# A change to a kernel

A Trainium2 kernel in Tile. Each change is traced through the code before it is run; then its result is given, and at the end why.

## The inputs

The reference program's inputs, by name, type and shape:

~~~text
x: float32 [32, 128, 512]
cond_1024: float32 [32, 512]
L0_cond_ln_g: float32 [512]
L0_cond_ln_b: float32 [512]
L0_cond_Wg: float32 [512, 512]
L0_cond_bg: float32 [512]
L0_cond_Wb: float32 [512, 512]
L0_cond_bb: float32 [512]
L0_cond_Wqkv: float32 [1536, 512]
L0_cond_bqkv: float32 [1536]
L0_cond_Wp: float32 [512, 512]
L0_cond_bp: float32 [512]
L0_cond_W1: float32 [2048, 512]
L0_cond_b1: float32 [2048]
L0_cond_W2: float32 [512, 2048]
L0_cond_b2: float32 [512]
L1_cond_norm1_w: float32 [512]
L1_cond_film1_w: float32 [512, 1024]
L1_cond_film1_b: float32 [1024]
L1_cond_q_w: float32 [512, 512]
L1_cond_q_b: float32 [512]
L1_cond_k_w: float32 [512, 512]
L1_cond_k_b: float32 [512]
L1_cond_v_w: float32 [512, 512]
L1_cond_v_b: float32 [512]
L1_cond_proj_w: float32 [512, 512]
L1_cond_proj_b: float32 [512]
L1_cond_norm2_w: float32 [512]
L1_cond_film2_w: float32 [512, 1024]
L1_cond_film2_b: float32 [1024]
L1_cond_mlp_w1: float32 [512, 2048]
L1_cond_mlp_b1: float32 [2048]
L1_cond_mlp_w2: float32 [2048, 512]
L1_cond_mlp_b2: float32 [512]
~~~

## The kernel

This version passes the check below.

~~~python
from contextlib import ExitStack
import concourse.bass as bass
import concourse.tile as tile
from concourse import mybir
from concourse.bass import ts
from concourse.masks import make_identity
from concourse._compat import with_exitstack
FP = mybir.dt.float32
FR = mybir.dt.float32r
AF = mybir.ActivationFunctionType
ALU = mybir.AluOpType
AX = mybir.AxisListType
B, N, D = 32, 128, 512
P = 128
KC = D // P
HEADS, HD = 16, 32
F = 4 * D
FC = F // P
G = 4
NG = B // G
EPS_LN = 1e-5
EPS_RMS = 1e-6
ISD = float(D) ** -0.5
C_BQ0, C_BK0, C_BV0, C_BK1, C_BV1, C_B1 = range(0, 24, 4)
NCOLS = C_B1 + FC
(R_BG, R_LNG, R_LNB, R_BB, R_SC1, R_SH1, R_N1, R_SC2, R_SH2, R_N2,
 R_BP0, R_BP1, R_B2, R_BQ1) = range(14)
PARTS = ((0, 0), (0, 1), (1, 0))
@with_exitstack
def cond_seq_kernel(ctx: ExitStack, tc, x, condT, wcond, w0, w1, wk1, wm1, wm2, cols, rows, out):
    nc = tc.nc
    ctx.enter_context(nc.allow_non_contiguous_dma(reason="broadcast rows"))
    const = ctx.enter_context(tc.tile_pool(name="const", bufs=1))
    big = ctx.enter_context(tc.tile_pool(name="big", bufs=19))
    dp = ctx.enter_context(tc.tile_pool(name="dp", bufs=6))
    pp = ctx.enter_context(tc.tile_pool(name="pp", bufs=8))
    lp = ctx.enter_context(tc.tile_pool(name="lp", bufs=7))
    sm = ctx.enter_context(tc.tile_pool(name="sm", bufs=4))
    dram = ctx.enter_context(tc.tile_pool(name="dram", bufs=1, space=bass.MemoryType.DRAM))
    ps_mm = ctx.enter_context(tc.tile_pool(name="ps_mm", bufs=2, space=bass.MemoryType.PSUM))
    ps_s = ctx.enter_context(tc.tile_pool(name="ps_s", bufs=2, space=bass.MemoryType.PSUM))
    ps_e = ctx.enter_context(tc.tile_pool(name="ps_e", bufs=4, space=bass.MemoryType.PSUM))
    def mm_tile(name):
        return ps_mm.tile([P, D], FP, tag="mm", name=name)
    def s_tile(name):
        return ps_s.tile([P, D], FP, tag="s", name=name)
    def e_bank(name):
        return ps_e.tile([P, D], FP, tag="e", name=name)
    def w_tile(name, dt=FR, shape=(P, KC, D)):
        return big.tile(list(shape), dt, tag="w", name=name)
    def d_tile(name, dt=FR, shape=(P, 2, D)):
        return dp.tile(list(shape), dt, tag="d", name=name)
    def p_tile(name, dt=FP, shape=(P, D)):
        return pp.tile(list(shape), dt, tag="p", name=name)
    def l_tile(name):
        return lp.tile([P, D], FP, tag="l", name=name)
    def r_tile(name):
        return const.tile([P, D], FP, tag="row", bufs=3, name=name)
    def chunks(t, n=KC):
        return t.rearrange("p (c f) -> p c f", c=n)
    def load(t, src, by=None):
        (by or nc.sync).dma_start(out=t, in_=src)
        return t
    def row_of(r, n=P, make=p_tile):
        t = make(f"row{r}")
        load(t[:n], rows[r].partition_broadcast(n))
        return t
    ident = const.tile([P, P], FP, name="ident")
    make_identity(nc, ident)
    nc.scalar.preload_act_table_set("natural_log_exp_and_others")
    neghalf = const.tile([P, 1], FP, name="neghalf")
    nc.gpsimd.memset(neghalf, -0.5)
    ones = const.tile([P, P], FP, name="ones")
    nc.gpsimd.memset(ones, 1.0)
    col = load(const.tile([P, NCOLS], FP, name="col"), cols)
    cT = load(const.tile([P, KC, B], FP, name="cT"), condT)
    pick = const.tile([P, G, P], FR, name="pick")
    rootd = const.tile([P, HD], FP, name="rootd")
    nc.vector.memset(rootd, float(D) ** 0.5)
    nmx = [const.tile([P, 4, 32], FP, name=f"nmx{j}") for j in range(2)]
    for t in nmx:
        nc.gpsimd.memset(t, 0.0)
    def split_sb(pair, sl, src, eng=None):
        hi, lo = (t[sl] for t in pair)
        nc.vector.tensor_copy(hi, src)
        (eng or nc.gpsimd).tensor_tensor(lo, src, hi.bitcast(FP), ALU.subtract)
    def split_ps(pair, sl, ps):
        hi, lo = (t[sl] for t in pair)
        nc.scalar.copy(hi, ps)
        nc.vector.tensor_tensor(lo, ps, hi.bitcast(FP), ALU.subtract)
    def w_pair(name):
        return w_tile(f"{name}h"), w_tile(f"{name}l")
    def d_pair(name):
        t = d_tile(name)
        return t[:, 0], t[:, 1]
    def load_split(name, src):
        pair = w_pair(name)
        for k in range(KC):
            st = load(p_tile(f"{name}s{k}"), src[:, k])
            split_sb(pair, (slice(None), k), st, nc.vector if k % 2 else nc.gpsimd)
        return pair
    def split_w(pair, raw, k, eng):
        hi, lo = (t[:, k] for t in pair)
        nc.scalar.copy(hi, raw[:, k])
        eng.tensor_tensor(lo, raw[:, k], hi.bitcast(FP), ALU.subtract)
    def sub(pair, *sl):
        return tuple(t[(slice(None), *sl)] for t in pair)
    def mm3(make, terms, done=None):
        calls = [(a[pa], b[pb]) for a, b in terms for pa, pb in PARTS]
        n = len(calls)
        st = {}
        def call(j):
            if j == 0:
                st["ps"] = make()
            nc.tensor.matmul(st["ps"], *calls[j], start=(j == 0), stop=(j == n - 1))
            if j == n - 1 and done:
                done(st["ps"])
        return [lambda j=j: call(j) for j in range(n)]
    def blocks(stream, n):
        def block(j):
            for call in stream[j : j + n]:
                call()
        return [lambda j=j: block(j) for j in range(0, len(stream), n)]
    def run(*streams):
        order = sorted(
            ((j + 0.5) / len(s), i, j) for i, s in enumerate(streams) for j in range(len(s))
        )
        for _, i, j in order:
            streams[i][j]()
    mod = [dram.tile([B, 2, D], FP, name=f"mod{j}") for j in range(3)]
    def cond_l0(wc, rows4, sel4):
        ps, psg = mm_tile("psc"), mm_tile("pscg")
        for q in (0, 96):
            nc.tensor.matmul(ps[q : q + B], sel4[:, q : q + 32], rows4, start=True, stop=False)
        nc.tensor.matmul(psg[:64], sel4[:, 32:96], rows4, start=True, stop=True)
        lng, lnb, a, b = (p_tile(f"c{nm}")[:B] for nm in ("lng", "lnb", "a", "b"))
        nc.scalar.copy(lng, psg[:B])
        nc.scalar.copy(lnb, psg[32 : 32 + B])
        yield
        for k in range(KC):
            for j, q in enumerate((0, 96)):
                nc.tensor.matmul(
                    ps[q : q + B], cT[:, k, :], wc[k // 2][:, 2 * j + k % 2],
                    start=False, stop=(k == KC - 1),
                )
        nc.scalar.copy(b, ps[96 : 96 + B])
        pairs = d_tile("cs")
        def parts(j, t):
            nc.sync.dma_start(out=mod[0][:, j], in_=t)
            nc.vector.tensor_copy(pairs[:B, j], t)
            nc.vector.tensor_tensor(
                pairs[32 : 32 + B, j], t, pairs[:B, j].bitcast(FP), ALU.subtract
            )
        nc.vector.tensor_tensor(a, ps[:B], lng, ALU.mult)
        parts(0, a)
        yield [pairs[: 2 * B, 0]]
        nc.vector.tensor_tensor(lnb, ps[:B], lnb, ALU.mult)
        nc.vector.tensor_tensor(b, b, lnb, ALU.add)
        parts(1, b)
        yield [pairs[: 2 * B, 1]]
    def cond_w(j):
        return load(w_tile(f"wc{j}", FP), wcond[:, j])
    def cond_layer(i, r_sc, r_sh, r_n):
        ws = [cond_w(2 + 2 * i + j) for j in range(2)]
        a = p_tile(f"ca{i}")
        for j, r in enumerate((r_sc, r_sh)):
            load(a[32 * j : 32 * j + 32], rows[r].partition_broadcast(32))
        n = row_of(r_n, B)[:B]
        def work():
            ps = mm_tile(f"psc{i}")
            for k in range(KC):
                for j in range(2):
                    nc.tensor.matmul(
                        ps[32 * j : 32 * j + 32], cT[:, k, :], ws[j][:, k],
                        start=(k == 0), stop=(k == KC - 1),
                    )
            nc.vector.tensor_tensor(a[: 2 * B], ps[: 2 * B], a[: 2 * B], ALU.add)
            nc.vector.scalar_tensor_tensor(a[:B], a[:B], 1.0, n, ALU.add, ALU.mult)
            for j in range(2):
                nc.sync.dma_start(out=mod[1 + i][:, j], in_=a[32 * j : 32 * j + 32])
        return work
    def mod_rows(layer, b):
        t = d_tile(f"mod{layer}_{b}", FP)
        load(
            t.rearrange("p a d -> p (a d)"),
            mod[layer][b].rearrange("a d -> (a d)").partition_broadcast(P),
        )
        return t[:, 0], t[:, 1]
    xs = [[x[ts(b, P), :] for b in range(B)]]
    for n in range(2):
        xs.append([dram.tile([P, D], FP, name=f"xs{n}_{b}") for b in range(B)])
    def load_x(layer, b, tag="x"):
        return load(l_tile(f"{tag}{layer}_{b}"), xs[layer][b])
    def stats_of(name, t, kind):
        st = sm.tile([P, 6], FP, tag="st", name=f"st{name}")
        nc.vector.bn_stats(st, t)
        mv = sm.tile([P, 2], FP, tag="mv", name=f"mv{name}")
        nc.vector.bn_aggr(mv, st)
        v = sm.tile([P, 1], FP, tag="v", name=f"v{name}")
        if kind == "ln":
            nc.vector.tensor_scalar(v, mv[:, 1:2], EPS_LN, None, ALU.add)
        else:
            nc.vector.scalar_tensor_tensor(
                v, mv[:, 0:1], mv[:, 0:1], mv[:, 1:2], ALU.mult, ALU.add
            )
            nc.vector.tensor_scalar(v, v, EPS_RMS, None, ALU.add)
        r = sm.tile([P, 1], FP, tag="r", name=f"r{name}")
        nc.gpsimd.tensor_tensor(r, v, neghalf, ALU.pow)
        return mv[:, 0:1], r
    hs = {}
    def spread(name, parts, b, sel):
        ps = mm_tile(name)
        nc.tensor.matmul(ps, sel[:, b], parts, start=True, stop=True)
        return ps
    class Prep:
        def __init__(self, layer, b, X=None, modulation=None):
            self.layer, self.b, self.name = layer, b, f"n{layer}_{b}"
            self.X = load_x(layer, b) if X is None else X
            self.sc, self.sh = modulation or mod_rows(layer, b)
            if layer == 1 and b % G == 0:
                us1[b // G] = sm.tile([P, G], FP, tag="us", name=f"us{self.name}")
        def stats(self):
            self.m, self.r = stats_of(self.name, self.X, "rms" if self.layer else "ln")
        def first(self):
            self.stats()
            self.scaled()
        def scaled(self):
            m = self.m
            self.h = p_tile(f"h{self.name}")
            if self.layer == 0:
                nc.vector.scalar_tensor_tensor(
                    self.h, self.X, m, self.sc, ALU.subtract, ALU.mult
                )
        def second(self):
            h, r = self.h, self.r
            if self.layer == 0:
                nc.vector.scalar_tensor_tensor(h, h, r, self.sh, ALU.mult, ALU.add)
                return
            nc.vector.scalar_tensor_tensor(h, self.X, r, self.sc, ALU.mult, ALU.mult)
            if self.layer == 2:
                nc.vector.tensor_tensor(h, h, self.sh, ALU.add)
                return
            nc.gpsimd.tensor_tensor(h, h, self.sh, ALU.add)
        def third(self):
            if self.layer != 1:
                return
            g, i = divmod(self.b, G)
            nc.vector.scalar_tensor_tensor(
                self.X, self.h, 1.0, wu, ALU.mult, ALU.mult, accum_out=us1[g][:, i : i + 1]
            )
        def rest(self):
            g, i = divmod(self.b, G)
            if i == 0:
                hs[self.layer, g] = (
                    w_pair(self.name),
                    w_tile(f"{self.name}f", FP) if self.layer == 1 else None,
                )
            pair, full = hs[self.layer, g]
            ps = s_tile(f"pst{self.name}")
            for c in range(KC):
                nc.tensor.transpose(ps[:, ts(c, P)], self.h[:, ts(c, P)], ident)
            sl = (slice(None), slice(None), ts(i, P))
            if self.layer == 1:
                hi, lo = (t[sl] for t in pair)
                nc.scalar.copy(full[sl], chunks(ps))
                nc.scalar.copy(hi, chunks(ps))
                nc.gpsimd.tensor_tensor(lo, full[sl], hi.bitcast(FP), ALU.subtract)
            else:
                split_ps(pair, sl, chunks(ps))
    us1 = {}
    def prep(*a):
        p = Prep(*a)
        p.first()
        p.second()
        p.third()
        return p.rest
    row0 = r_tile("row0")
    wu = r_tile("wu")
    row1 = r_tile("row1")
    W0 = {}
    qk, vs, es, os_, mT = {}, {}, {}, {}, {}
    def weighted(name, w, o):
        acc = p_tile(name)
        nc.vector.tensor_scalar(acc, w[0], col[:, o : o + 1], None, ALU.mult)
        for k in range(1, KC):
            nc.vector.scalar_tensor_tensor(
                acc, w[k], col[:, o + k : o + k + 1], acc, ALU.mult, ALU.add
            )
        return acc
    def over_rows(name, acc):
        ps = mm_tile(name)
        nc.tensor.matmul(ps, ones, acc, start=True, stop=True)
        return ps
    def l0_row(got):
        acc, bp = got
        nc.vector.scalar_tensor_tensor(
            row0, over_rows("psrow0", acc), ISD, bp, ALU.mult, ALU.add
        )
    def values0(b):
        g, i = divmod(b, G)
        hT = hs[0, g][0]
        def done(ps):
            if i == 0:
                vs[g] = w_tile(f"v{g}", FP)
            nc.scalar.copy(vs[g][:, i], ps)
        return mm3(
            lambda: mm_tile(f"psv{b}"),
            [(sub(hT, k, ts(i, P)), sub(W0["v"], k)) for k in range(KC)],
            done,
        )
    def qk0(s):
        g, c = divmod(s, KC)
        hT = hs[0, g][0]
        qk[s] = d_tile(f"qk{s}", FP)
        streams = []
        for a, (nm, bias) in enumerate((("q", C_BQ0), ("k", C_BK0))):
            def done(ps, a=a, bias=bias):
                nc.scalar.activation(
                    qk[s][:, a], ps, AF.Identity, bias=col[:, bias + c : bias + c + 1], scale=1.0
                )
            streams.append(mm3(
                lambda nm=nm: mm_tile(f"ps{nm}{s}"),
                [(sub(W0[nm], k, ts(c, P)), sub(hT, k)) for k in range(KC)],
                done,
            ))
        return streams
    def energies(s):
        banks = [e_bank(f"pse{s}_{r}") for r in range(4)]
        q, k = qk[s][:, 0], qk[s][:, 1]
        def call(i, r):
            nc.tensor.matmul(
                banks[r][:, ts(i, P)],
                q[32 * r : 32 * r + 32, ts(i, P)],
                k[32 * r : 32 * r + 32, ts(i, P)],
                start=True, stop=True,
            )
        run([lambda i=i, r=r: call(i, r) for i in range(G) for r in range(4)])
        t = nmx[s % 2]
        nm = sm.tile([P, 4, G], FP, tag="nm", name=f"nm{s}")
        for r in range(4):
            nc.vector.tensor_reduce(nm[:, r], chunks(banks[r]), AX.X, ALU.max, negate=True)
        nc.vector.tensor_copy(t[:, :, :G].bitcast(FR), nm)
        nc.vector.tensor_tensor(t[:, :, G : 2 * G], nm, t[:, :, :G], ALU.subtract)
    def maxima(s):
        ps = e_bank(f"psm{s}")[:, :P]
        nc.tensor.transpose(ps, nmx[s % 2].rearrange("p r j -> p (r j)"), ident)
        mT[s] = sm.tile([P, P], FR, tag="mT", name=f"mT{s}", bufs=2)
        nc.scalar.copy(mT[s], ps)
    def exponentials(s):
        banks = [e_bank(f"pst{s}_{r}") for r in range(4)]
        q, k = qk[s][:, 0], qk[s][:, 1]
        for i in range(G):
            for r in range(4):
                rr = slice(32 * r, 32 * r + 32)
                nc.tensor.matmul(
                    banks[r][:, ts(i, P)], pick[rr, i], mT[s][rr], start=True, stop=False
                )
            for r in range(4):
                rr = slice(32 * r, 32 * r + 32)
                nc.tensor.matmul(
                    banks[r][:, ts(i, P)], k[rr, ts(i, P)], q[rr, ts(i, P)],
                    start=False, stop=True,
                )
        es[s] = []
        for r in range(4):
            e = p_tile(f"e{s}_{r}")
            nc.scalar.activation(e, banks[r], AF.Exp)
            es[s].append(e)
    def heads_out(s):
        g, c = divmod(s, KC)
        e, v = es.pop(s), vs[g]
        if c == 0:
            os_[g] = w_pair(f"o{g}")
        pso, pss = s_tile(f"pso{s}"), s_tile(f"pss{s}")
        for i in range(G):
            for r in range(4):
                rr = slice(32 * r, 32 * r + 32)
                nc.tensor.matmul(
                    pso[rr, ts(i, P)], v[:, i, 32 * (4 * c + r) : 32 * (4 * c + r) + 32],
                    e[r][:, ts(i, P)], start=True, stop=True,
                )
        for r in range(4):
            nc.tensor.matmul(
                pss[32 * r : 32 * r + 32], rootd, e[r], start=True, stop=True
            )
        w = p_tile(f"rs{s}")
        nc.scalar.activation(w, pss, AF.Ln)
        nc.scalar.activation(w, w, AF.Exp, scale=-1.0)
        nc.vector.tensor_tensor(pss, pss, w, ALU.mult)
        nc.vector.tensor_tensor(w, pso, w, ALU.mult)
        nc.vector.scalar_tensor_tensor(w, pss, 2.0, w, ALU.subtract, ALU.mult, reverse0=True)
        hi, lo = (t[:, c] for t in os_[g])
        nc.scalar.copy(hi, w)
        nc.gpsimd.tensor_tensor(lo, w, hi.bitcast(FP), ALU.subtract)
    class End:
        def __init__(self, b):
            self.b = b
            self.X = load_x(0, b, "xe")
            self.sc, self.sh = mod_rows(0, b)
        def bias(self):
            nc.gpsimd.tensor_tensor(self.X, self.X, row0, ALU.add)
        def stream(self):
            g, i = divmod(self.b, G)
            def done(ps):
                self.ps = ps
            return mm3(
                lambda: mm_tile(f"psp{self.b}"),
                [(sub(os_[g], k, ts(i, P)), sub(W0["p"], k)) for k in range(KC)],
                done,
            )
        def add(self):
            nc.vector.tensor_tensor(self.X, self.ps, self.X, ALU.add)
        def first(self):
            X = self.X
            m, self.r = stats_of(f"e{self.b}", X, "ln")
            self.t = p_tile(f"te{self.b}")
            nc.vector.scalar_tensor_tensor(self.t, X, m, self.sc, ALU.subtract, ALU.mult)
            nc.gpsimd.tensor_tensor(X, X, self.sh, ALU.add)
        def second(self):
            X = self.X
            nc.vector.scalar_tensor_tensor(X, self.t, self.r, X, ALU.mult, ALU.add)
            nc.sync.dma_start(out=xs[1][self.b], in_=X)
    cq = const.tile([P, KC], FP, name="cq")
    W1 = {}
    def l1_wu(acc):
        nc.scalar.copy(wu, over_rows("pswu", acc))
    w1d = [dram.tile([P, KC, D], FP, name=f"w1dm{q}") for q in "hl"]
    def l1_m(a, bb):
        banks = [e_bank(f"psm{c}") for c in range(KC)]
        def call(k, c):
            nc.tensor.matmul(
                banks[c], a[k][:, ts(c, P)], bb[k], start=(k == 0), stop=(k == KC - 1)
            )
        def done(c):
            pair = d_pair(f"w1m{c}")
            split_ps(pair, (slice(None),), banks[c])
            for t, q in zip(pair, w1d):
                nc.sync.dma_start(out=q[:, c], in_=t.bitcast(FP))
        return [lambda k=k, c=c: call(k, c) for k in range(KC) for c in range(KC)], done
    def l1_load():
        W1["m"] = w_pair("w1m")
        for t, q in zip(W1["m"], w1d):
            load(t.bitcast(FP), q)
    def l1_vp(a, bb, c):
        if c == 0:
            W1["vp"] = w_pair("w1vp")
        ps = mm_tile(f"psvp{c}")
        for k in range(KC):
            nc.tensor.matmul(ps, a[:, k], bb[k], start=(k == 0), stop=(k == KC - 1))
        split_ps(W1["vp"], (slice(None), c), ps)
    def l1_cq(c):
        w, bq = load(p_tile(f"wk{c}"), wk1[:, c]), row_of(R_BQ1)
        def work():
            nc.vector.scalar_tensor_tensor(
                w, w, 1.0, bq, ALU.mult, ALU.mult, accum_out=cq[:, c : c + 1]
            )
        return work
    def l1_row(got):
        acc, bp = got
        nc.vector.tensor_tensor(row1, over_rows("psrow1", acc), bp, ALU.add)
    Ts, V1, S1 = {}, {}, {}
    def keys1(g):
        hT = hs[1, g][0]
        Ts[g] = w_tile(f"T{g}", FP)
        calls = []
        for c in range(KC):
            def done(ps, c=c):
                nc.scalar.activation(
                    Ts[g][:, c], ps, AF.Identity, bias=cq[:, c : c + 1], scale=1.0
                )
            calls.append(mm3(
                lambda c=c: (e_bank if g or c else mm_tile)(f"psT{g}_{c}"),
                [(sub(W1["m"], k, ts(c, P)), sub(hT, k)) for k in range(KC)],
                done,
            ))
        return calls
    def values1(g):
        hT = hs[1, g][0]
        calls = []
        for i in range(G):
            def done(ps, i=i):
                if i % 2 == 0:
                    V1[g, "t"] = w_tile(f"V{g}_{i}", FR, (P, 2, 2, D))
                t = V1[g, "t"]
                V1[g, i] = t[:, i % 2, 0], t[:, i % 2, 1]
                split_ps(V1[g, i], (slice(None),), ps)
            calls.append(mm3(
                lambda i=i: mm_tile(f"psV{g}_{i}"),
                [(sub(hT, k, ts(i, P)), sub(W1["vp"], k)) for k in range(KC)],
                done,
            ))
        return calls
    def scores1(g):
        full = hs[1, g][1]
        ps = e_bank(f"pss{g}")
        S1[g] = ps
        def call(i, c):
            nc.tensor.matmul(
                ps[:, ts(i, P)], Ts[g][:, c, ts(i, P)], full[:, c, ts(i, P)],
                start=(c == 0), stop=(c == KC - 1),
            )
        return [lambda i=i, c=c: call(i, c) for i in range(G) for c in range(KC)]
    def softmax1(g):
        ps, us = S1[g], us1[g]
        nm = sm.tile([P, G], FP, tag="nm", name=f"nm1_{g}")
        nc.vector.tensor_reduce(nm, chunks(ps), AX.X, ALU.max)
        nc.vector.tensor_tensor(nm, nm, us, ALU.add)
        nc.vector.tensor_tensor(nm, us, nm, ALU.subtract)
        nc.vector.tensor_scalar(nm, nm, ISD, None, ALU.mult)
        total = sm.tile([P, G], FP, tag="total", name=f"total1_{g}")
        e = p_tile(f"e1_{g}")
        for i in range(G):
            nc.scalar.activation(
                e[:, ts(i, P)], ps[:, ts(i, P)], AF.Exp,
                bias=nm[:, i : i + 1], scale=ISD, accum_out=total[:, i : i + 1],
            )
        S1[g] = e, total
    def divided1(g):
        e, total = S1[g]
        inv = sm.tile([P, G], FP, tag="inv", name=f"inv1_{g}")
        nc.vector.reciprocal(inv, total)
        nc.vector.tensor_tensor(
            chunks(e), chunks(e), inv[:, :, None].to_broadcast([P, G, P]), ALU.mult
        )
        S1[g] = e
    def turn1(g):
        e = S1[g]
        pst = s_tile(f"psaT{g}")
        for i in range(G):
            nc.tensor.transpose(pst[:, ts(i, P)], e[:, ts(i, P)], ident)
        aT = d_pair(f"aT{g}")
        split_ps(aT, (slice(None),), pst)
        S1[g] = aT
    class Out:
        def __init__(self, b):
            self.b = b
            self.X = load_x(1, b, "xe")
        def bias(self):
            nc.gpsimd.tensor_tensor(self.X, self.X, row1, ALU.add)
        def stream(self):
            X = self.X
            g, i = divmod(self.b, G)
            def done(ps):
                nc.vector.tensor_tensor(X, ps, X, ALU.add)
                nc.sync.dma_start(out=xs[2][self.b], in_=X)
            return mm3(
                lambda: e_bank(f"pso1_{self.b}"), [(sub(S1[g], ts(i, P)), V1[g, i])], done
            )
    wa, wb = {}, {}
    def layer2(g):
        hT = hs[2, g][0]
        def hidden(f):
            ps = mm_tile(f"psh{g}_{f}")
            run(mm3(
                lambda: ps,
                [(sub(wa[f // 4], k, ts(f % 4, P)), sub(hT, k)) for k in range(KC)],
            ))
            u = p_tile(f"u{g}_{f}")
            nc.scalar.activation(u, ps, AF.Gelu, bias=col[:, C_B1 + f : C_B1 + f + 1], scale=1.0)
            pair = d_pair(f"u{g}_{f}s")
            split_sb(pair, (slice(None),), u, nc.vector)
            return pair
        us = []
        for f in range(3):
            us.append(hidden(f))
            yield
        accs = [e_bank(f"acc{g}_{i}") for i in range(G)]
        for f in range(FC):
            if 3 <= f + 2 < FC:
                us.append(hidden(f + 2))
            between(g, f)
            for i in range(G):
                for j, (pa, pb) in enumerate(PARTS):
                    nc.tensor.matmul(
                        accs[i], us[f][pa][:, ts(i, P)], wb[f // 4][pb][:, f % 4, :],
                        start=(f == 0 and j == 0), stop=(f == FC - 1 and j == len(PARTS) - 1),
                    )
        for i in range(G):
            b = g * G + i
            X = load_x(2, b, "xe")
            nc.gpsimd.tensor_tensor(X, X, row2, ALU.add)
            nc.vector.tensor_tensor(X, accs[i], X, ALU.add)
            nc.sync.dma_start(out=out[ts(b, P), :], in_=X)
    STEPS = KC * NG
    ENGINES = mybir.EngineType
    ordered = {ENGINES.PE, ENGINES.DVE, ENGINES.Activation, ENGINES.Pool}
    def by_chunk(tiles, j):
        return [tiles[k // 2][:, 2 * j + k % 2] for k in range(KC)]
    def load_two(name, src, by=None):
        tiles = [w_tile(f"{name}{h}", FP) for h in range(2)]
        for k in range(KC):
            dst = tiles[k // 2].rearrange("p (j k) d -> p j k d", j=2)[:, :, k % 2]
            load(dst, src[:, :2, k], by)
        return tiles
    raw, L1 = {}, {}
    with tc.manual_schedule(engines=ordered):
        rows4 = p_tile("rows4")[:4]
        load(rows4, rows[R_BG : R_BB + 1])
        wc = load_two("wc", wcond)
        X0 = [load_x(0, i) for i in range(G)]
        sel4 = p_tile("sel4")[:4, :P]
        nc.vector.tensor_copy(
            sel4.rearrange("p (r j) -> p r j", r=4), ident[:4, :4, None].to_broadcast([4, 4, 32])
        )
        sel = p_tile("sel", FR, (P, G, P))[: 2 * B]
        for j in range(2):
            nc.vector.tensor_copy(
                sel[32 * j : 32 * j + B],
                ident[32 * j : 32 * j + B, 32 * j : 32 * j + G, None].to_broadcast([B, G, P]),
            )
        cond = cond_l0(wc, rows4, sel4)
        next(cond)
        w1r = load_two("w1r", w1, nc.scalar)
        l1a, l1b = (by_chunk(w1r, j) for j in range(2))
        for r in range(4):
            rows_r = slice(32 * r, 32 * r + 32)
            nc.vector.tensor_tensor(
                pick[rows_r],
                ident[rows_r, 32 * r : 32 * r + G, None].to_broadcast([32, G, P]),
                ident[rows_r, 32 * r + G : 32 * r + 2 * G, None].to_broadcast([32, G, P]),
                ALU.add,
            )
        preps = [Prep(0, i, X0[i], (None, None)) for i in range(G)]
        parts = next(cond)
        for nm, j in (("q", 0), ("k", 1), ("v", 2)):
            raw[nm] = load(w_tile(f"w0r{nm}", FP), w0[:, j], nc.scalar)
        preps[0].stats()
        parts += next(cond)
        preps[1].stats()
        W0.update({nm: w_pair(f"w0{nm}") for nm in "qk"})
        product, product_end = l1_m(l1a, l1b)
        run(product[:4])
        for i, p in enumerate(preps):
            p.sc, p.sh = (spread(f"spread{i}{j}", parts[j], i, sel) for j in range(2))
            p.scaled()
            p.second()
            if i + 2 < G:
                preps[i + 2].stats()
            run(product[4 + 2 * i : 6 + 2 * i])
            if i:
                preps[i - 1].rest()
            if i == 1:
                for k in range(KC):
                    split_w(W0["q"], raw["q"], k, nc.gpsimd)
        run(product[12:])
        preps[-1].rest()
        for k in range(KC):
            split_w(W0["k"], raw["k"], k, nc.vector)
        first = [Prep(0, G), Prep(0, G + 1)]
        raw["p"] = load(w_tile("w0rp", FP), w0[:, 3])
        W0["v"] = w_pair("w0v")
        for k in range(KC):
            if k % 2 == 0:
                product_end(k)
                product_end(k + 1)
            split_w(W0["v"], raw["v"], k, nc.vector if k == 3 else nc.gpsimd)
        for stream in qk0(0):
            run(stream)
        for p in first:
            p.first()
            p.second()
        run(values0(0))
        run(values0(1))
        first[0].rest()
        for i in range(2, G):
            run(values0(i))
        W0["p"] = w_pair("w0p")
    ready = first[1]
    def l1_chunk(j, c):
        return load(p_tile(f"w1c{j}_{c}", FP, (P, KC, P)), w1[:, j, :, ts(c, P)])
    def row_stage():
        t = load(w_tile("w1r3", FP), w1[:, 3])
        L1[3] = [t[:, k] for k in range(KC)]
    def stage(work, get):
        def begin():
            got = get()
            return lambda: work(got)
        return begin
    extras = {
        0: stage(l1_wu, lambda: weighted("wwu", l1a, C_BK1)),
        1: stage(
            l0_row,
            lambda: (weighted("wrow0", [raw["p"][:, k] for k in range(KC)], C_BV0), row_of(R_BP0)),
        ),
        2: lambda: cond_layer(0, R_SC1, R_SH1, R_N1),
        3: lambda: cond_layer(1, R_SC2, R_SH2, R_N2),
        26: row_stage,
        27: stage(l1_row, lambda: (weighted("wrow1", L1[3], C_BV1), row_of(R_BP1))),
    }
    for c in range(KC):
        extras[8 + 2 * c] = lambda c=c: L1.update(cq=l1_cq(c))
        extras[9 + 2 * c] = lambda: L1["cq"]()
        extras[STEPS - KC + c] = stage(
            lambda a, c=c: l1_vp(a, L1[3], c), lambda c=c: l1_chunk(2, c)
        )
    FIRST1 = STEPS - G - 1
    def coming(s):
        if s + G + 2 < B:
            return Prep(0, s + G + 2)
        return Prep(1, s - FIRST1) if s >= FIRST1 else None
    with tc.manual_schedule(engines=ordered):
        new, end = coming(0), None
        staged = None
        for s in range(STEPS):
            q, k = qk0(s + 1) if s + 1 < STEPS else ([], [])
            energies(s)
            if ready:
                ready.third()
                ready.rest()
            if new:
                new.first()
            if end:
                end.bias()
            run(q)
            if s == STEPS - 1:
                staged()
                staged = None
            maxima(s)
            if end:
                run(end.stream())
                end.add()
                end.first()
            elif staged:
                staged()
                staged = None
            if new:
                new.second()
            exponentials(s)
            if end:
                end.second()
            if s == 0:
                staged = extras[0]()
            if s < KC:
                split_w(W0["p"], raw["p"], s, nc.gpsimd)
            coming_stage = extras[s + 1]() if s + 1 in extras else None
            run(k)
            if s == STEPS - 1:
                K = keys1(0)
                run(K[0])
            heads_out(s)
            ready, new = new, coming(s + 1) if s + 1 < STEPS else None
            end = End(s + 1 - G) if s + 1 >= G else None
            if s + G < B:
                run(values0(s + G))
            if staged:
                staged()
            staged = coming_stage
            if s == STEPS - 2:
                l1_load()
        ends = [end]
        ready.third()
        ready.rest()
        new = Prep(1, G + 1)
        for u in range(3 * G - 1):
            if u % 3 == 0:
                new.first()
                ready, new = new, Prep(1, G + 2 + u // 3)
            elif u % 3 == 1 and u < 9:
                ready.second()
            i, q = divmod(u, 2)
            if i < G and q:
                ends[i].bias()
                run(ends[i].stream())
                ends[i].add()
                ends[i].first()
                if i + 1 < G:
                    ends.append(End((NG - 1) * G + i + 1))
            else:
                if u == 2 * (G - 1):
                    V = values1(0)
                run(K[i + 1] if i + 1 < G else V[max(i - G + 1, u - 2 * G + 1)])
                if 0 < i <= G and not q:
                    ends[i - 1].second()
            if u % 3 == 2 and u < 9:
                ready.third()
                ready.rest()
        def w_piece(name, src, pair, k):
            st = load(p_tile(f"{name}s{k}"), src[:, k])
            split_sb(pair, (slice(None), k), st, nc.vector if k % 2 else nc.gpsimd)
        def preparation(j):
            return Prep(1, j) if j < B else Prep(2, j - B) if j < B + G else None
        for g in range(NG - 1):
            K, V = keys1(g + 1), values1(g + 1)
            outs = []
            run(scores1(g))
            softmax1(g)
            for u in range(2 * G):
                if u < G:
                    outs.append(Out(g * G + u))
                if u % 2 == 0:
                    if ready:
                        ready.second()
                elif new:
                    new.first()
                run(K[u] if u < G else V[u - G])
                if u % 2:
                    if ready:
                        ready.third()
                        ready.rest()
                    ready, new = new, preparation(new.b + (new.layer - 1) * B + 1) if new else None
                if u == 0:
                    divided1(g)
                if u == 1:
                    turn1(g)
                if 1 <= u <= G:
                    outs[u - 1].bias()
                if 3 <= u <= 6:
                    run(outs[u - 3].stream())
                if g == NG - 2:
                    d, src, nm = ((wa, wm1, "a"), (wb, wm2, "b"))[u // G]
                    if u % G == 0:
                        d[0] = w_pair(f"w2{nm}0")
                    w_piece(f"w2{nm}0", src[:, 0], d[0], u % G)
        g = NG - 1
        outs = [Out(g * G + i) for i in range(G)]
        run(scores1(g))
        softmax1(g)
        mlp = layer2(0)
        next(mlp)
        divided1(g)
        next(mlp)
        turn1(g)
        for o in outs:
            o.bias()
        next(mlp)
        for o in outs:
            run(o.stream())
    def ff(q):
        wa[q] = load_split(f"w2a{q}", wm1[:, q])
    def fb(q):
        wb[q] = load_split(f"w2b{q}", wm2[:, q])
    ff(1)
    fb(1)
    row2 = load(r_tile("row2"), rows[R_B2].partition_broadcast(P))
    rest2 = {}
    def between(g, f):
        if g == 0 and f < 8 and f % 2 == 0:
            (ff, fb)[f // 2 % 2](2 + f // 4)
        if g + 1 == NG:
            return
        b = (g + 1) * G
        i, q = divmod(f, 3)
        if i < G and q == 0:
            rest2[i] = prep(2, b + i)
        if i < G and q == 2:
            rest2[i]()
    for g in range(NG):
        for _ in mlp if g == 0 else layer2(g):
            pass
def kernel(**inputs):
    import numpy as np
    import concourse.bacc as bacc
    from concourse.bass_utils import run_bass_kernel_spmd
    a = {k: np.asarray(v) for k, v in inputs.items()}
    def by_parts(*ws):
        w = np.concatenate(ws, axis=1)
        k, m = w.shape
        return w.reshape(k // P, P, m // D, D).transpose(1, 2, 0, 3)
    def chunked(v):
        return v.reshape(-1, P).T
    wqkv = a["L0_cond_Wqkv"].reshape(D, 3, D)
    bqkv = a["L0_cond_bqkv"].reshape(D, 3)
    f1b, f2b = a["L1_cond_film1_b"], a["L1_cond_film2_b"]
    cols = np.concatenate(
        [
            chunked(v)
            for v in (
                bqkv[:, 0], bqkv[:, 1], bqkv[:, 2],
                a["L1_cond_k_b"], a["L1_cond_v_b"], a["L1_cond_mlp_b1"],
            )
        ],
        axis=1,
    )
    rows = np.stack(
        [
            a["L0_cond_bg"], a["L0_cond_ln_g"], a["L0_cond_ln_b"], a["L0_cond_bb"],
            f1b[:D], f1b[D:], a["L1_cond_norm1_w"], f2b[:D], f2b[D:], a["L1_cond_norm2_w"],
            a["L0_cond_bp"], a["L1_cond_proj_b"], a["L1_cond_mlp_b2"], a["L1_cond_q_b"],
        ]
    )
    feeds = {
        "x": a["x"].reshape(B * N, D),
        "condT": a["cond_1024"].reshape(B, KC, P).transpose(2, 1, 0),
        "wcond": by_parts(
            a["L0_cond_Wg"].T, a["L0_cond_Wb"].T, a["L1_cond_film1_w"], a["L1_cond_film2_w"]
        ),
        "w0": by_parts(wqkv[:, 0].T, wqkv[:, 1].T, wqkv[:, 2].T, a["L0_cond_Wp"].T),
        "w1": by_parts(
            a["L1_cond_q_w"].T, a["L1_cond_k_w"].T, a["L1_cond_v_w"].T, a["L1_cond_proj_w"]
        ),
        "wk1": a["L1_cond_k_w"].reshape(KC, P, D).transpose(1, 0, 2),
        "wm1": by_parts(a["L1_cond_mlp_w1"]),
        "wm2": a["L1_cond_mlp_w2"].reshape(4, KC, P, D).transpose(2, 0, 1, 3),
        "cols": cols,
        "rows": rows,
    }
    nc = bacc.Bacc("TRN2", target_bir_lowering=False, num_devices=1, dynamic_dma_scratch_size=4096)
    arrays, args = {}, []
    for name, v in feeds.items():
        v = np.ascontiguousarray(v)
        arrays[f"in_{name}"] = v
        args.append(
            nc.dram_tensor(
                f"in_{name}", v.shape, mybir.dt.from_np(v.dtype), kind="ExternalInput"
            ).ap()
        )
    args.append(nc.dram_tensor("out_dram", (B * N, D), FP, kind="ExternalOutput").ap())
    with tile.TileContext(nc, schedule_with_timeline_sim=True) as tc:
        cond_seq_kernel(tc, *args)
    r = run_bass_kernel_spmd(nc, [arrays], core_ids=[0])
    return r.results[0]["out_dram"].reshape(B, N, D)
~~~

## The check

Each version is built for the chip and then run in the instruction-level simulator with its race detector on. The run must end, and the outputs must be finite and agree with the reference within bounds. A version can fail by a data race, a semaphore race, a deadlock, NaN or inf, wrong values, a read of memory that it has not written, or a refusal by the build. The simulator fills memory that was never written with NaN and refuses most reads of bytes that still belong to an earlier tile. Tile gives a tile its slot at its first write; tiles of one tag take their slots in the order in which the code first writes them, while other ready work may be reordered; a deadlock over slots is found when the kernel is built.

## Change 1, to the kernel above

~~~diff
--- before.py
+++ after.py
@@ -393,10 +393,11 @@
         nc.scalar.copy(hi, w)
         nc.gpsimd.tensor_tensor(lo, w, hi.bitcast(FP), ALU.subtract)
     class End:
-        def __init__(self, b):
+        def __init__(self, b, late=False):
             self.b = b
             self.X = load_x(0, b, "xe")
-            self.sc, self.sh = mod_rows(0, b)
+            if not late:
+                self.sc, self.sh = mod_rows(0, b)
         def bias(self):
             nc.gpsimd.tensor_tensor(self.X, self.X, row0, ALU.add)
         def stream(self):
@@ -410,6 +411,12 @@
             )
         def add(self):
             nc.vector.tensor_tensor(self.X, self.ps, self.X, ALU.add)
+        def put_off(self):
+            self.held = dram.tile([P, D], FP, name=f"held{self.b}")
+            nc.sync.dma_start(out=self.held, in_=self.X)
+        def take_up(self):
+            self.X = load(l_tile(f"xl{self.b}"), self.held)
+            self.sc, self.sh = mod_rows(0, self.b)
         def first(self):
             X = self.X
             m, self.r = stats_of(f"e{self.b}", X, "ln")
@@ -565,37 +572,54 @@
             us.append(hidden(f))
             yield
         accs = [e_bank(f"acc{g}_{i}") for i in range(G)]
+        coming, outs = {}, []
         for f in range(FC):
             if 3 <= f + 2 < FC:
                 us.append(hidden(f + 2))
-            between(g, f)
+            if g == 0:
+                for piece in pieces[f]:
+                    piece()
+            if g + 1 < NG:
+                i, q = divmod(f - 4, 2)
+                if q == 0 and 0 <= i < G:
+                    coming[i] = Prep(2, (g + 1) * G + i)
+                if q == 0 and 0 < i <= G:
+                    coming[i - 1].first()
+                if q == 1 and 0 < i <= G:
+                    coming[i - 1].second()
+            if f >= FC - G:
+                outs.append(load_x(2, g * G + f - FC + G, "xe"))
+            if f == FC - 1:
+                for X in outs:
+                    nc.gpsimd.tensor_tensor(X, X, row2, ALU.add)
             for i in range(G):
                 for j, (pa, pb) in enumerate(PARTS):
                     nc.tensor.matmul(
                         accs[i], us[f][pa][:, ts(i, P)], wb[f // 4][pb][:, f % 4, :],
                         start=(f == 0 and j == 0), stop=(f == FC - 1 and j == len(PARTS) - 1),
                     )
-        for i in range(G):
-            b = g * G + i
-            X = load_x(2, b, "xe")
-            nc.gpsimd.tensor_tensor(X, X, row2, ALU.add)
+                if g + 1 < NG and f >= FC - 2 and i % 2:
+                    coming[(f - FC + 2) * 2 + i // 2].rest()
+        for i, X in enumerate(outs):
             nc.vector.tensor_tensor(X, accs[i], X, ALU.add)
-            nc.sync.dma_start(out=out[ts(b, P), :], in_=X)
+            nc.sync.dma_start(out=out[ts(g * G + i, P), :], in_=X)
     STEPS = KC * NG
     ENGINES = mybir.EngineType
     ordered = {ENGINES.PE, ENGINES.DVE, ENGINES.Activation, ENGINES.Pool}
     def by_chunk(tiles, j):
         return [tiles[k // 2][:, 2 * j + k % 2] for k in range(KC)]
-    def load_two(name, src, by=None):
+    def load_two(name, src):
         tiles = [w_tile(f"{name}{h}", FP) for h in range(2)]
         for k in range(KC):
             dst = tiles[k // 2].rearrange("p (j k) d -> p j k d", j=2)[:, :, k % 2]
-            load(dst, src[:, :2, k], by)
+            load(dst, src[:, :2, k])
         return tiles
     raw, L1 = {}, {}
     with tc.manual_schedule(engines=ordered):
         rows4 = p_tile("rows4")[:4]
         load(rows4, rows[R_BG : R_BB + 1])
+        w1r = load_two("w1r", w1)
+        l1a, l1b = (by_chunk(w1r, j) for j in range(2))
         wc = load_two("wc", wcond)
         X0 = [load_x(0, i) for i in range(G)]
         sel4 = p_tile("sel4")[:4, :P]
@@ -610,8 +634,8 @@
             )
         cond = cond_l0(wc, rows4, sel4)
         next(cond)
-        w1r = load_two("w1r", w1, nc.scalar)
-        l1a, l1b = (by_chunk(w1r, j) for j in range(2))
+        product, product_end = l1_m(l1a, l1b)
+        run(product[:8])
         for r in range(4):
             rows_r = slice(32 * r, 32 * r + 32)
             nc.vector.tensor_tensor(
@@ -628,21 +652,18 @@
         parts += next(cond)
         preps[1].stats()
         W0.update({nm: w_pair(f"w0{nm}") for nm in "qk"})
-        product, product_end = l1_m(l1a, l1b)
-        run(product[:4])
         for i, p in enumerate(preps):
             p.sc, p.sh = (spread(f"spread{i}{j}", parts[j], i, sel) for j in range(2))
             p.scaled()
             p.second()
             if i + 2 < G:
                 preps[i + 2].stats()
-            run(product[4 + 2 * i : 6 + 2 * i])
+            run(product[8 + 2 * i : 10 + 2 * i])
             if i:
                 preps[i - 1].rest()
             if i == 1:
                 for k in range(KC):
                     split_w(W0["q"], raw["q"], k, nc.gpsimd)
-        run(product[12:])
         preps[-1].rest()
         for k in range(KC):
             split_w(W0["k"], raw["k"], k, nc.vector)
@@ -667,7 +688,7 @@
         W0["p"] = w_pair("w0p")
     ready = first[1]
     def l1_chunk(j, c):
-        return load(p_tile(f"w1c{j}_{c}", FP, (P, KC, P)), w1[:, j, :, ts(c, P)])
+        return load(d_tile(f"w1c{j}_{c}", FP, (P, KC, P)), w1[:, j, :, ts(c, P)])
     def row_stage():
         t = load(w_tile("w1r3", FP), w1[:, 3])
         L1[3] = [t[:, k] for k in range(KC)]
@@ -739,7 +760,7 @@
                 run(K[0])
             heads_out(s)
             ready, new = new, coming(s + 1) if s + 1 < STEPS else None
-            end = End(s + 1 - G) if s + 1 >= G else None
+            end = End(s + 1 - G, s + 1 == STEPS) if s + 1 >= G else None
             if s + G < B:
                 run(values0(s + G))
             if staged:
@@ -762,15 +783,13 @@
                 ends[i].bias()
                 run(ends[i].stream())
                 ends[i].add()
-                ends[i].first()
+                ends[i].put_off()
                 if i + 1 < G:
-                    ends.append(End((NG - 1) * G + i + 1))
+                    ends.append(End((NG - 1) * G + i + 1, True))
             else:
                 if u == 2 * (G - 1):
                     V = values1(0)
                 run(K[i + 1] if i + 1 < G else V[max(i - G + 1, u - 2 * G + 1)])
-                if 0 < i <= G and not q:
-                    ends[i - 1].second()
             if u % 3 == 2 and u < 9:
                 ready.third()
                 ready.rest()
@@ -785,8 +804,15 @@
             run(scores1(g))
             softmax1(g)
             for u in range(2 * G):
-                if u < G:
-                    outs.append(Out(g * G + u))
+                if 0 < u <= G:
+                    outs.append(Out(g * G + u - 1))
+                late = ends[g] if g < G else None
+                if late and u == 0:
+                    late.take_up()
+                if late and u == 2:
+                    late.first()
+                if late and u == 4:
+                    late.second()
                 if u % 2 == 0:
                     if ready:
                         ready.second()
@@ -802,8 +828,8 @@
                     divided1(g)
                 if u == 1:
                     turn1(g)
-                if 1 <= u <= G:
-                    outs[u - 1].bias()
+                if 2 <= u <= G + 1:
+                    outs[u - 2].bias()
                 if 3 <= u <= 6:
                     run(outs[u - 3].stream())
                 if g == NG - 2:
@@ -825,28 +851,19 @@
         next(mlp)
         for o in outs:
             run(o.stream())
-    def ff(q):
-        wa[q] = load_split(f"w2a{q}", wm1[:, q])
-    def fb(q):
-        wb[q] = load_split(f"w2b{q}", wm2[:, q])
-    ff(1)
-    fb(1)
-    row2 = load(r_tile("row2"), rows[R_B2].partition_broadcast(P))
-    rest2 = {}
-    def between(g, f):
-        if g == 0 and f < 8 and f % 2 == 0:
-            (ff, fb)[f // 2 % 2](2 + f // 4)
-        if g + 1 == NG:
-            return
-        b = (g + 1) * G
-        i, q = divmod(f, 3)
-        if i < G and q == 0:
-            rest2[i] = prep(2, b + i)
-        if i < G and q == 2:
-            rest2[i]()
-    for g in range(NG):
-        for _ in mlp if g == 0 else layer2(g):
-            pass
+        row2 = load(r_tile("row2"), rows[R_B2].partition_broadcast(P))
+        pieces = [[] for _ in range(FC)]
+        order = [(d, src, nm, q, k) for q in range(1, 4) for d, src, nm in
+                 ((wa, wm1, "a"), (wb, wm2, "b")) for k in range(KC)]
+        def piece(d, src, nm, q, k):
+            if k == 0:
+                d[q] = w_pair(f"w2{nm}{q}")
+            w_piece(f"w2{nm}{q}", src[:, q], d[q], k)
+        for n, args in enumerate(order):
+            pieces[max(0, (n - 1) // 3)].append(lambda args=args: piece(*args))
+        for g in range(NG):
+            for _ in mlp if g == 0 else layer2(g):
+                pass
 def kernel(**inputs):
     import numpy as np
     import concourse.bacc as bacc
~~~

### Trace

1. The hunks, in order.
 - `End.__init__` gets `late`, which skips `mod_rows` (tag "d").
 - `put_off` and `take_up` add DRAM tiles `held{b}` and an "l" tile `xl{b}`.
 - `layer2` gets `coming`, `outs`, `pieces`, early `load_x` and late `rest()` (tags l, d, p, w, s).
 - `load_two` loses `by`; the `w1r` loads move before `wc`.
 - `l1_m` starts earlier, with new slices 8 and `8+2i:10+2i` (four "e" banks).
 - `l1_chunk` moves from tag "p" to tag "d".
 - The last four `End`s are put off to the layer 1 loop at `u` 0, 2 and 4.
 - `Out` creation and bias shift by one `u`.
 - The final section enters `manual_schedule`; `between`, `ff` and `fb` give way to `pieces`.

2. Start of the kernel. `product` has 4*4 = 16 calls. `run(product[:8])` issues k=0,1. Then i=0..3 issue 8:10, 10:12, 12:14 and 14:16. All 16 run before `product_end(0)`, and each bank sees `start` at k=0 and `stop` at k=3. Does another "e" tile need a slot meanwhile? `cond_l0` and `spread` take `mm_tile`, `rest` takes `s_tile`, and the first other "e" user is `energies(0)`, after all `product_end` calls. Separate banks also keep the open groups from clearing each other's bits. `w1r` is loaded by `load_two` before `by_chunk` is read. In "w" only the order of `w1r` and `wc` changes.

3. `l1_chunk` in "d", six slots. Chunk c is loaded in step 27+c, after `exponentials(s)`. In step s, when `run(q)` writes `qk[s+1]`, the live tiles are `qk[s]`, the mod of `new`, the mod of `end` and `chunk(s)`: the fifth slot is taken. At the load of chunk s+1, `qk[s]` and both mods are dead (`exponentials`, `new.second`, `end.first`), so `qk[s+1]`, `chunk(s)` and the new chunk make 3, and the next two mods make 5. At s=31 `staged()` reads chunk 3. A chunk is 4*128*4 = 2048 bytes, below the 4096 of the tag, so the pool does not grow.

4. Put-off ends. In the step s=31, `End(28, True)` is made; `End(27)` still has its mods. In the u loop, u=1,3,5,7 give i=0..3: `bias`, `stream`, `add`, `put_off`, and 29, 30, 31 are appended with `late` True. So `ends` has four entries. Is `self.sc` read anywhere before `take_up`? Only `first` reads it, and the loop no longer calls `first` or `second`. The even trips still run K[1..3] and V[0], and u=8,9,10 still run V[1], V[2], V[3].

5. `held{b}` is written by `nc.sync.dma_start(out=self.held, in_=self.X)` and read by `load(l_tile(...), self.held)`. The Trainium skill's DMA page says that one queue does not order a read after a write and that the completion semaphore must be waited on. Both accesses go through one tracked DRAM tile, so the dependency is emitted. Each b has its own name, as the simultaneously live `xs{n}_{b}` tiles have.

6. Who reads `xs[1][28..31]`? `late.second()` writes them at g=0..3, u=4. At g=0 `new` is Prep(1,9), and four more come per g: `new` is 25 at the start of g=4, so Prep(1,28) is created at g=4, u=5. The write of 31 is at g=3. `Out(28..31)` come later still. The order holds for all four.

7. Slots in the layer 1 loop, in code order.
 - "l": at u=3 after `Out` the live tiles are ready.X, new.X, xl, outs 0, 1 and 2, which is 6. `third` frees one before the next `Prep`. At u=4 outs[0] is gone after its stream, so the count is again 6 of 7.
 - "d": at u=0 ready, new and late make 3. At u=1 the ready mod is gone, and `aT` and the next mod join: 4.
 - sm tag "r": ready, late and new, at most 3 of 4.
 - "p": `te`, `e1` and the `h` tiles stay under 8; the w2 pieces run only at g=6, where `late` is None.

8. `Out` indices. Outs 0..3 are created at u=1..4, biased at u=2..5 and streamed at u=3..6. Creation leads bias and bias leads stream each time; `turn1` at u=1 precedes the first stream.

9. `pieces` in `layer2(0)`. Piece n runs at f = max(0,(n-1)//3). `wa[1]` is n=0..3, at f=0; hidden(4) runs at f=2. `wb[1]` is n=4..7, done at f=2, read at f=4. `wa[2]` (8..11) is done at f=3, read by hidden(8) at f=6. `wb[2]` (12..15) is done at f=4, read at f=8. `wa[3]` (16..19) is done at f=6, read by hidden(12) at f=10. `wb[3]` (20..23) is done at f=7, read at f=12. Names: the three early `next(mlp)` calls only reach the `yield`s, so neither `row2` nor `pieces` is looked up before it is assigned. Inside `layer2`, `coming` and `outs` are locals.

10. "w" in layer 2, 19 slots. Four quarters of `wa` and `wb` as pairs take 16, and `hs[2,g]` takes 2: 18. Does `hs[2,g+1]` make 20? Its first write is in `rest()` at f=14, after that trip's matmuls of i=1. The last read of `hs[2,g]` is hidden(15) at f=13. So the count stays 18. V7 tiles are last read by the `o.stream()` calls, before `pieces[0]`.

11. The other tags in layer 2.
 - "d": us[f], us[f+1] and us[f+2] make 3. Prep i is loaded at f=4+2i and last read by `second` at f=7+2i, so two mods overlap: 5 of 6.
 - "p": at f=13 three `h` tiles plus one `u`, then four `h` tiles: 4. Pieces end at f=7, when only `h` 0 lives.
 - "l": coming X 3 lives to f=13 while outs load at f=12..15, so at most 4 or so.
 - "e": four accumulators. The next g's accumulators are first written after this g's adds.
 - "s": one `pst` per `rest`, another bank than the accumulators, so `start` flags do not meet.

12. `rest` selection: f=14 with i=1,3 gives coming 0,1; f=15 gives 2,3. All four `first` (f=6,8,10,12) and `second` (7,9,11,13) precede. Group 0 of layer 2 comes from `preparation(32..35)`, complete at g=6, u=7. `Prep(2, b)` loads `xs[2][b]`, all written by the outs before f=0.

13. `row2` is the fourth tile of tag "row" with 3 slots. `row0` is last read by the last `bias` of the ends loop, u=7, well before. The added Pool operations `X + row2` use SBUF only, so the PSUM ban does not touch them; the add of `accs[i]` is on DVE with one PSUM input. The output row is `ts(g * G + i, P)` for outs[i], loaded with b = g*G + f - 12: the same block.

14. Weighing. No count passes its pool in code order, and every moved read has its write earlier under a tracked tile. The riskiest new access is the first write of `hs[2,g+1]`, with 18 of 19 "w" slots live; it closes on `f >= FC - 2` against hidden(15) at f=13. Next is the `held` round trip, closed by the single tracked DRAM tile. The version is expected to pass.

Verdict before the run: it passes the check (chance of passing: 88 in 100).

### Result

The version passed the check. It also gave the right result on a Trainium2 chip.

## Why change 1 passed

A near version deadlocked:

~~~text
DeadlockException: Deadlock detected!
Tile x2_9_10314 (needed by I-10315, InstDMACopy from kernel.py::62) is waiting for a slot of tag 'l' of pool 'lp' (bufs=7); all of that tag's slots are held by x2_6_9839, x2_7_10004, x2_8_10268, xe2_0_10115, xe2_1_10149, xe2_2_10163, xe2_3_10184.
Tile w2b3l_9878 (needed by I-9882, InstTensorTensor from kernel.py::86) is waiting for a slot of tag 'w' of pool 'big' (bufs=19); all of that tag's slots are held by n2_0h_9201, n2_0l_9202, n2_4h_9700, n2_4l_9701, w2a0h_9169, w2a0l_9170, w2a1h_9562, w2a1l_9563, w2a2h_9678, w2a2l_9679, w2a3h_9823, w2a3l_9824, w2b0h_9324, w2b0l_9325, w2b1h_9624, w2b1l_9625, w2b2h_9735, w2b2l_9736, w2b3h_9877.
[cut]
~~~

From that version to this one:

~~~diff
--- before.py
+++ after.py
@@ -581,13 +581,11 @@
                     piece()
             if g + 1 < NG:
-                if f == 0:
-                    coming[0] = Prep(2, (g + 1) * G)
-                i, q = divmod(f, 4)
-                if q == 0:
-                    coming[i].first()
-                if q == 1:
-                    coming[i].second()
-                    if i + 1 < G:
-                        coming[i + 1] = Prep(2, (g + 1) * G + i + 1)
+                i, q = divmod(f - 4, 2)
+                if q == 0 and 0 <= i < G:
+                    coming[i] = Prep(2, (g + 1) * G + i)
+                if q == 0 and 0 < i <= G:
+                    coming[i - 1].first()
+                if q == 1 and 0 < i <= G:
+                    coming[i - 1].second()
             if f >= FC - G:
                 outs.append(load_x(2, g * G + f - FC + G, "xe"))
@@ -601,6 +599,6 @@
                         start=(f == 0 and j == 0), stop=(f == FC - 1 and j == len(PARTS) - 1),
                     )
-            if g + 1 < NG and f % 4 == 2:
-                coming[f // 4].rest()
+                if g + 1 < NG and f >= FC - 2 and i % 2:
+                    coming[(f - FC + 2) * 2 + i // 2].rest()
         for i, X in enumerate(outs):
             nc.vector.tensor_tensor(X, accs[i], X, ALU.add)
~~~

The place that decides is tag "w", 19 slots. By f=7 of `layer2(0)` the four quarters of `wa` and `wb` hold 16, and `hs[2,0]` holds 2 until `hidden(15)` at f=13. A pair for `hs[2,1]` in that window makes 20. `if g + 1 < NG and f >= FC - 2 and i % 2:` puts its first write at f=14, behind the last read of `hs[2,0]`, so the peak is 18.

The near version called `coming[f // 4].rest()` at f=2. Its message lists `n2_0h/l`, `n2_4h/l`, eight `w2a` tiles, six of `w2b0` to `w2b2`, and `w2b3h`: 19, with `w2b3l` waiting. I-9882 is the split of piece n=20, at f=6. `hs[2,0]` is freed only by `hidden(15)`, behind the f=12 matmuls that read `wb[3]` in the kept PE order, so the wait closes on itself. The wait of `x2_9` on tag "l" is likely a consequence: `xe2_0` to `xe2_3` wait for the accumulators, and `x2_6` for work at f=8 and f=9.

The earlier kernel also wrote `hs[2,1]` at f=2. Its layer 2 loop stood outside `manual_schedule`, so `hidden(15)` could likely run ahead of the matmuls needing `wb[3]`. The deciding rule, slots at first write plus kept engine order, comes from the check's text, the code and the message.

The trace in hindsight. The forecast was right. Step 10 decided it: it counts 16 + 2 = 18, asks whether `hs[2,g+1]` makes 20, and closes that with the first write at f=14 against `hidden(15)` at f=13. The near run shows that same pair held too early. Recounted: the piece schedule of step 9 (`wb[3]` done at f=7), the 6 of 7 "l" slots in step 7, the 5 of 6 "d" slots in steps 3 and 11, and Prep(1,28) at g=4, u=5 in step 6 all hold. Step 10 leaves out why the order binds: the loop now lies in `manual_schedule`. Step 5 leans on Tile's tracking of the `held` tile; the clean race check and the right result on the chip settle it for this run.

To carry over. When a loop moves under a kept engine order, recount each tag, its other tiles included, at the first write of the next group's tiles and at every later first write in that tag, and where the old group's tiles and all the others together exceed the tag's slots, check that the last read of the old group's tiles precedes that write without passing through an instruction that needs a still-waiting tile of that tag.
